# A change to a kernel

A Trainium2 kernel in raw Bass. Each change is traced through the code before it is run; then its result is given, and at the end why.

## The inputs

From the reference program:

~~~python
kernel_name = 'mk_seq_preln_d1_jaxref_r8_4f601a'
_drawn_inputs = setup_inputs
def setup_inputs(seed: int=0):
    np.random.seed(seed)
    _w = jnp.asarray
    def _L0_attn_setup():
        import jax, jax.numpy as jnp
        import numpy as np
        DIM = 128
        B, T = (4, 512)
        CAP = 10.0
        EPS_N = 1e-06
        EPS_RMS = 1e-08
        def softcap(x, a=CAP):
            return a * jnp.tanh(x / a)
        key = jax.random.key(seed)
        k1, k2 = jax.random.split(key)
        x = jax.random.normal(k1, (B, T, DIM), dtype=jnp.float32)
        W = jax.random.normal(k2, (DIM, 4 * DIM), dtype=jnp.float32) / np.sqrt(DIM)
        b = jnp.zeros((4 * DIM,), dtype=jnp.float32)
        input_bias = -jnp.ones((DIM,), dtype=jnp.float32)
        scale = jnp.ones((DIM,), dtype=jnp.float32)
        return {'x': x, 'W': W, 'b': b, 'input_bias': input_bias, 'scale': scale}
    _L0_attn_in = _L0_attn_setup()
    def _L0_ffn_setup():
        import jax, jax.numpy as jnp
        import numpy as np
        B, S, D, H, E, K, F = (1, 128, 128, 16, 8, 2, 512)
        def layernorm(x, g, b, eps=1e-05):
            m = x.mean(-1, keepdims=True)
            v = ((x - m) ** 2).mean(-1, keepdims=True)
            return (x - m) * jax.lax.rsqrt(v + eps) * g + b
        key = jax.random.key(seed)
        ks = jax.random.split(key, 8)
        n = lambda k, shape, sc: jax.random.normal(k, shape, dtype=jnp.float32) * sc
        return {'x': n(ks[0], (B, S, D), 1.0), 'w_qkv': n(ks[1], (D, 3 * D), D ** (-0.5)), 'w_o': n(ks[2], (D, D), D ** (-0.5)), 'g1': jnp.ones((D,), jnp.float32), 'b1': jnp.zeros((D,), jnp.float32), 'wg': n(ks[3], (D, E), D ** (-0.5)), 'w1': n(ks[4], (E, D, F), D ** (-0.5)), 'bb1': jnp.zeros((E, F), jnp.float32), 'w2': n(ks[5], (E, F, D), F ** (-0.5)), 'bb2': jnp.zeros((E, D), jnp.float32), 'g2': jnp.ones((D,), jnp.float32), 'b2': jnp.zeros((D,), jnp.float32)}
    _L0_ffn_in = _L0_ffn_setup()
    _d = {'L0_attn_x': _L0_attn_in['x'], 'L0_attn_W': _L0_attn_in['W'], 'L0_attn_b': _L0_attn_in['b'], 'L0_attn_input_bias': _L0_attn_in['input_bias'], 'L0_attn_scale': _L0_attn_in['scale'], 'L0_ffn_w_qkv': _L0_ffn_in['w_qkv'], 'L0_ffn_w_o': _L0_ffn_in['w_o'], 'L0_ffn_g1': _L0_ffn_in['g1'], 'L0_ffn_b1': _L0_ffn_in['b1'], 'L0_ffn_wg': _L0_ffn_in['wg'], 'L0_ffn_w1': _L0_ffn_in['w1'], 'L0_ffn_bb1': _L0_ffn_in['bb1'], 'L0_ffn_w2': _L0_ffn_in['w2'], 'L0_ffn_bb2': _L0_ffn_in['bb2'], 'L0_ffn_g2': _L0_ffn_in['g2'], 'L0_ffn_b2': _L0_ffn_in['b2']}
    _x0 = _d['L0_attn_x']
    _d['L0_attn_x'] = jax.random.normal(jax.random.fold_in(jax.random.key(seed), 1), (32, 256, 128), dtype=_x0.dtype)
    del _x0
    return _d
def setup_inputs(seed=0):
    import zlib
    import numpy as np
    out = dict(_drawn_inputs(seed))
    spreads = {'L0_attn_b': (0.0, 0.1),
     'L0_attn_input_bias': (-1.0, 0.6),
     'L0_attn_scale': (1.0, 0.2),
     'L0_ffn_g1': (1.0, 0.2),
     'L0_ffn_b1': (0.0, 0.1),
     'L0_ffn_bb1': (0.0, 0.427),
     'L0_ffn_bb2': (0.0, 0.301),
     'L0_ffn_g2': (1.0, 0.2),
     'L0_ffn_b2': (0.0, 0.1)}
    factors = {}
    for name, (base, spread) in spreads.items():
        noise = np.random.default_rng([zlib.crc32(name.encode()), seed]).standard_normal(out[name].shape)
        drawn = base * np.exp(spread * noise) if base else spread * noise
        out[name] = jnp.asarray(drawn.astype(out[name].dtype))
    for name, factor in factors.items():
        out[name] = (out[name] * factor).astype(out[name].dtype)
    return out
~~~

## The kernel

This version passes the check below. Parts that the changes do not touch are left out, as marked.

~~~python
import concourse.bass as bass
from concourse import mybir
from contextlib import ExitStack
fp32 = mybir.dt.float32
f32r = mybir.dt.float32r
bf16 = mybir.dt.bfloat16
u32 = mybir.dt.uint32
i32 = mybir.dt.int32
ALU = mybir.AluOpType
ACT = mybir.ActivationFunctionType
AX = mybir.AxisListType
P = 128
B, T, D = 32, 256, 128
NTILE = B * T // P
LN_EPS = 1e-5
# ... lines 16 to 19 left out
class Count:
    def __init__(self, base, slope=0, i=None):
        self.base, self.slope, self.i = base, slope, i
    def __add__(self, n):
        return Count(self.base + n, self.slope, self.i)
    def __sub__(self, n):
        return self + -n
    def __mul__(self, n):
        return Count(self.base * n, self.slope * n, self.i)
    __rmul__ = __mul__
    def turn(self, buffers):
        return Count(self.base // buffers, self.slope // buffers, self.i)
    def of(self, buffers):
        return self.base % buffers
    def value(self):
        return self.base if self.i is None else self.i * self.slope + self.base
    def most(self, n):
        return Count(min(self.base, n)) if self.i is None else self
    def exists(self, count):
        return self.i is not None or 0 <= self.base < count
def need(engine, sem, count):
# ... lines 41 to 43 left out
    engine.wait_ge(sem, count.value())
def need_apart(engine, met, *needs):
    needs = [(sem, count) for sem, count in needs if count.i is not None or count.base > 0]
    assert all(count.base > 0 for _, count in needs)
    values = [engine.to_reg(count.value()) if count.i is not None else count.base for _, count in needs]
# ... lines 49 to 65 stand in the diff
    ctx = ExitStack()
    with ctx:
# ... lines 68 to 74 stand in the diff
        b_col = sb("a_b_col", [P, 4])
        ib_col = sb("a_ib_col", [P, 1])
# ... lines 77 to 80 left out
        eps_ln = sb("a_eps_ln", [P, 1])
        eps_n = sb("a_eps_n", [P, 1])
        eps_rms = sb("a_eps_rms", [P, 1])
        X = sb("a_X", [P, 4, 4, D])
# ... lines 85 to 123 left out
        s_load = sem("a_load")
        s_prep = sem("a_prep")
        s_whi = sem("a_whi")
        s_x = [sem(f"a_x{k}") for k in range(4)]
# ... lines 128 to 135 left out
        s_xlo = sem("a_xlo")
# ... lines 137 to 140 left out
        s_sp = sem("a_sp_s")
        s_it = sem("a_it")
        s_in = sem("a_in")
        s_zt = sem("a_zt")
        s_ot = sem("a_ot")
# ... lines 146 to 160 left out
        s_rms = sem("a_rms")
# ... lines 162 to 177 stand in the diff
                    g = s - 2
                    need_apart(sync, (s_load, 64), (s_x1, g - 1))
                    sync.dma_start(XR[:, g.of(2)], x_t[:, bass.ds((g * 4).value(), 4), :]).then_inc(s_xr[g.of(2)], 16)
                if (s - 4).exists(GROUPS):
# ... lines 182 to 192 stand in the diff
                    g = s - 1
                    j = g.of(2)
                    need_apart(pool, (s_prep, 1), (s_it, g + 1), (s_ia, g - 1))
# ... lines 196 to 202 left out
                    nc.gpsimd.tensor_tensor(f_arg[:, :].rearrange("p (b t) -> p b t", b=2), M[:, j, :, 1:T + 1],
                                            f_sum[:, :].rearrange("p (b t) -> p b t", b=2), ALU.subtract).then_inc(s_fa, 1)
                if (s - 3).exists(GROUPS):
                    g = s - 3
                    j = g.of(2)
                    need(pool, s_y, g + 1)
# ... lines 209 to 217 stand in the diff
            def step(s):
# ... lines 219 to 266 left out
                if g.exists(GROUPS):
                    need(act, s_xt, g + 1)
                    need(act, s_g, 4 * (g - 1))
                    nc.scalar.copy(xt_hi[:, g.of(2)], ps_t[:, g.of(2)]).then_inc(s_xhi, 1)
                g = s - 3
                if g.exists(GROUPS):
# ... lines 273 to 279 left out
                    nc.scalar.activation(ln_ss[:, :], ss[:, :], ACT.Ln, bias=eps_rms[:, :], scale=1.0 / D).then_inc(s_lnss, 1)
# ... lines 281 to 289 stand in the diff
            nc.vector.memset(eps_rms[:, :], 4 * RMS_EPS).then_inc(s_prep, 1)
            nc.vector.memset(M[:, :, :, 0:1], 0.0).then_inc(s_prep, 1)
            dve.wait_ge(s_load, 64)
            nc.vector.tensor_tensor(bias_i[:, :], b_col[:, GI:GI + 1], ib_col[:, :], ALU.add).then_inc(s_prep, 1)
            dve.wait_ge(s_prep, 3)
            nc.vector.tensor_scalar(bias_i[:, :], bias_i[:, :], -1.0 / CAP, None, ALU.mult).then_inc(s_prep, 1)
            nc.vector.tensor_scalar(bias_o[:, :], b_col[:, GO:GO + 1], 0.5, None, ALU.mult).then_inc(s_prep, 1)
            dve.wait_ge(s_whi, 1)
            nc.vector.tensor_tensor(w_lo[:, :], w_f[:, :], w_hi[:, :].bitcast(fp32), ALU.subtract).then_inc(s_prep, 1)
            def step(s):
# ... lines 300 to 370 left out
                if g.exists(GROUPS):
                    need(dve, s_rms, g + 1)
                    need(dve, s_x1, g - 1)
                    for t in range(4):
                        last = nc.vector.scalar_tensor_tensor(out=Y[:, g.of(2), t, :], in0=ps_h[:, g.of(2), t * P:(t + 1) * P],
# ... lines 376 to 384 stand in the diff
                if g.exists(GROUPS):
                    need(pe, s_xn, g + 1)
                    need(pe, s_xlo, g - 1)
# ... lines 388 to 391 left out
                if g.exists(GROUPS):
                    need(pe, s_xlo, g + 1)
                    for c, freed in ((GI, s_it), (GF, s_sp), (GO, s_ot), (GZ, s_zt)):
# ... lines 395 to 398 left out
                        nc.tensor.matmul(ps_g[:, c], w_hi[:, w], xt_hi[:, g.of(2)], start=False, stop=True).then_inc(s_g, 1)
                g = s - 2
                if g.exists(GROUPS):
                    need(pe, s_h2, g + 1)
                    need(pe, s_y, g - 1)
# ... lines 404 to 410 stand in the diff
ROWS = PARTS * HD
M_ROW = ROWS
VW = 32
STEP_V = 8 * VW + HD + 1
# ... lines 415 to 420 stand in the diff
TILE = SUB * P
# ... lines 422 to 424 left out
ROW = D + 2
# ... lines 426 to 437 left out
def send_steps():
    at, s, ready = {}, 0, 0
    while ready < B:
        room = 2 if s >= B + 4 or s >= B - 8 and s % 2 == 0 else 1
        while ready < B and room and s >= LAST[BATCH_OF[ready]] + SEND_LAG:
            at.setdefault(s, []).append(ready)
            ready += 1
            room -= 1
        s += 1
# ... lines 447 to 453 stand in the diff
    ctx = ExitStack()
    with ctx:
        def sb(name, shape, dt=fp32):
# ... lines 457 to 462 stand in the diff
        wo = sb("b_wo", [P, D])
        g_b = sb("b_g", [P, 1, D])
        b_b = sb("b_b", [P, 1, D])
        eps_ln = sb("b_eps", [P, 1])
        zero_row = sb("b_zero", [HEADS, T])
        X = sb("b_X", [P, NB, 2, D])
# ... lines 469 to 477 left out
        V = sb("b_V", [P, NB, 2, 2 * STEP_V])
# ... lines 479 to 488 stand in the diff
        mv1 = sb("b_mv1", [P, 2, 2])
# ... lines 490 to 494 left out
        wg = sb("b_wg", [P, E])
# ... lines 496 to 516 left out
        base = kept["base"]
# ... lines 518 to 522 left out
        count = sb("r_count", [P, E, 1])
        base_i = sb("r_base_i", [P, E], i32)
        n_tiles = sb("r_n_tiles", [P, E])
# ... lines 526 to 535 stand in the diff
        s_fill = sem("b_fill")
        s_x = [sem(f"b_x{k}") for k in range(NB)]
# ... lines 538 to 544 left out
        s_xlo = sem("b_xlo")
# ... lines 546 to 561 left out
        s_ot = sem("b_ot")
# ... lines 563 to 576 left out
        s_rl = sem("b_rl")
        s_fillr = sem("b_fillr")
# ... lines 579 to 600 left out
        block = ctx.enter_context(nc.Block())
# ... lines 602 to 606 left out
        def by_set(w):
            return w[:, 2 * D:].rearrange("p (k s x) -> p s k x", k=2, s=2)
        def by_place(w):
            return w[:, 2 * D:].rearrange("p (s k x) -> p s k x", k=2, s=2)
        WRITES, READS = 3 * 16, 5 * 16
        FILLED = 3 + 2 * NQ
        def by_head(w, c, j):
            return w[:, c * D:(c + 1) * D].rearrange("p (g j r) -> p j r g", g=NG, j=NJ)[:, j]
        def by_dim(w, c, j):
# ... lines 616 to 631 stand in the diff
                    need(sync, s_mtc, b + 1)
                    sync.dma_start(QK[M_ROW:M_ROW + 1, n, 0:NJ].rearrange("o j g n -> o (j g) n").bitcast(fp32), mt[:, :].bitcast(fp32)).then_inc(s_mr[n], 16)
                if (s - 1).exists(B):
                    b, n = s - 1, (s - 1).of(NQ)
# ... lines 636 to 642 left out
                    if b.base < NQ:
                        sync.wait_ge(s_fill, FILLED - 2 * (NQ - 1 - n))
                    sync.dma_start(QK[M_ROW:M_ROW + 1, n, 0:NJ].rearrange("o j g n -> o (j g) n").bitcast(fp32), zero_row[:, :]).then_inc(s_qkr[n], 16)
                if (s - 1).exists(B):
                    b, n = s - 1, (s - 1).of(NQ)
                    need(sync, s_qkw[n], b.turn(NQ) * WRITES + WRITES)
# ... lines 649 to 656 stand in the diff
                    sync.wait_ge(s_fills, 1)
                    sync.dma_start(kept["g_b"][:, 0, :], dram["g2"].partition_broadcast(P)).then_inc(s_brow, 16)
                    sync.dma_start(kept["b_b"][:, 0, :], dram["b2"].partition_broadcast(P)).then_inc(s_brow, 16)
                    sync.dma_start(dram["slots"][E * REGION * TILE:, :].rearrange("(p u) d -> p u d", u=SUB), pads[:, :, :]).then_inc(s_pad, 16)
            sync.wait_ge(s_s, 12 * B)
            for e in range(E):
                sync.dma_start(kept["w2"][:, e, 0:F].rearrange("p (c d) -> p c d", c=NF), dram["w2"][e].rearrange("(c p) d -> p c d", p=P)).then_inc(s_brow, 16)
                sync.dma_start(kept["w2"][:, e, F:F + NF], dram["bb1"][e].rearrange("(c p) -> p c", p=P), allow_slow_non_contiguous=True).then_inc(s_brow, 16)
            sync.dma_start(kept["w2"][:, :, F + NF], dram["bb2"].rearrange("e d -> d e"), allow_slow_non_contiguous=True).then_inc(s_brow, 16)
# ... lines 666 to 672 left out
        def _(pool):
            nc.gpsimd.memset(zero_row[:, :], 0.0).then_inc(s_fill, 1)
            nc.gpsimd.memset(V[:, :, :, :], 0.0).then_inc(s_fill, 1)
            pool.wait_ge(s_fill, 2)
# ... lines 677 to 685 stand in the diff
            nc.gpsimd.iota(dest[:, :, :], pattern=[[P, NTILE], [B * T, TOPK]], base=0, channel_multiplier=1)
            nc.gpsimd.memset(ones_b[:, :], 1.0)
            nc.gpsimd.memset(tri[:, :], 1.0).then_inc(s_fillr, 1)
            pool.wait_ge(s_fillr, 1)
            nc.gpsimd.affine_select(out=tri[:, :], in_=tri[:, :], compare_op=ALU.is_gt, fill=0.0, base=0,
                                    pattern=[[1, P]], channel_multiplier=-1).then_inc(s_fillr, 1)
            pool.wait_ge(s_fillr, 2)
# ... lines 693 to 721 left out
            def step(s):
                c, d = s - 4, s - 6
                for g in range(NG):
                    if c.exists(B):
                        mask(c, g)
                    if g == 0 and d.exists(B):
                        r = d.of(RING)
                        need(pool, s_h0, d + 1)
                        need(pool, s_h, d)
                        nc.gpsimd.tensor_tensor(H1[:, :, :], H0[:, :, :], g_b[:, :, :].to_broadcast([P, 2, D]), ALU.mult).then_inc(s_h1, 1)
                        need(pool, s_h1, d + 1)
                        need(pool, s_sent[r], d.turn(RING) * 64)
                        nc.gpsimd.tensor_tensor(pay[:, r, :, :, 0:D], H1[:, :, :].unsqueeze(2).to_broadcast([P, 2, TOPK, D]),
                                                b_b[:, :, :].unsqueeze(1).to_broadcast([P, 2, TOPK, D]), ALU.add).then_inc(s_h, 1)
                        if d.base in LAST:
                            targets(LAST.index(d.base))
                    for c_out in SENDS.get(s.base, []):
# ... lines 739 to 757 stand in the diff
                    nc.scalar.activation(PT[:, g % 2, u], ps_s[:, (3 * g + u) % 2], ACT.Exp, scale=HD ** -0.5).then_inc(s_e, 1)
            def evac_o(b, k):
                need(act, s_pv, 4 * b + (2 * k + 2))
                need(act, s_ott, 2 * b + (k - 1))
                nc.scalar.copy(OT[:, k], ps_o[:, k]).then_inc(s_ot, 1)
            def step(s):
                n, a, b1, c, p, q, r = s, s - 1, s - 3, s - 4, s - 5, s - 6, s - 7
# ... lines 765 to 817 left out
                if routed is not None:
                    act.wait_ge(s_rank, routed + 1)
                    need(act, s_rt, Count(ROUTE_OPS * routed))
                    nc.scalar.copy(RK[:, 0:2 * BATCHES[routed] + 1].rearrange("p t e -> p (t e)"), ps_x[:, 0, 3 * P:3 * P + (2 * BATCHES[routed] + 1) * E]).then_inc(s_rk, 1)
                if c.exists(B):
                    exps(c, 3)
                if n.exists(B):
                    need(act, s_mv, n + 1)
                    need(act, s_rstd, n)
                    nc.scalar.activation(lnv[:, :], mv[:, :, 1], ACT.Ln, bias=eps_ln[:, :]).then_inc(s_lnv, 1)
# ... lines 828 to 834 stand in the diff
                    act.wait_ge(s_s, 12 * B)
                    for e in range(E):
# ... lines 837 to 848 stand in the diff
                    need(dve, s_mt, b - (NB - 1))
                    if u < 4:
                        scores, out = ps_m[:, u % 3].rearrange("p (j k) -> p j k", j=4), m_neg[:, b.of(NB), 0, u::NG]
# ... lines 852 to 854 left out
                    nc.vector.tensor_reduce(out, scores, AX.X, ALU.max, negate=True).then_inc(s_red, 1)
# ... lines 856 to 957 left out
            def step(s):
                n, a, b, b1, c, p, q = s, s - 1, s - 2, s - 3, s - 4, s - 5, s - 6
# ... lines 960 to 1028 left out
                    reduces(b, 4, 6)
                if c.exists(B):
# ... lines 1031 to 1039 stand in the diff
                        dve.wait_ge(s_w1hi, e + 1)
# ... lines 1041 to 1052 stand in the diff
                    last = nc.tensor.matmul(out[:, (t + 1) * E:].rearrange("p (t e) -> p t e", e=E), ones_b[:, :],
                                            MK[:, t:t + 1].to_broadcast([P, n - t, E]), start=False, stop=(t == n - 1), skip_group_check=True)
# ... lines 1055 to 1060 stand in the diff
                    q = 3 * g + u
                    need(pe, s_e, 12 * c + (q - 1))
                    if u == 0:
                        nc.tensor.matmul(ps_s[:, q % 2].rearrange("p (j q) -> p j q", j=NJ), QK[:, n, NJ, g, P:T], QK[:, n, 0:NJ, g, P:T],
                                         start=True, stop=True).then_inc(s_s, 1)
                    else:
                        nc.tensor.matmul(ps_s[:, q % 2].rearrange("p (j q) -> p j q", j=2), QK[:, n, NJ, g, 0:P], QK[:, n, 2 * u - 2:2 * u, g, :],
# ... lines 1068 to 1073 stand in the diff
                    need(pe, s_red, 12 * b + (u - 2))
# ... lines 1075 to 1105 left out
            def step(s):
                a, b, b1, c, p, r = s - 1, s - 2, s - 3, s - 4, s - 5, s - 7
# ... lines 1108 to 1115 left out
                    values(p, 3)
# ... lines 1117 to 1122 stand in the diff
                        last = nc.tensor.transpose(ps_x[:, 1, t * P:(t + 1) * P], XN[:, a.of(NB), t, :], ident[:, :])
# ... lines 1124 to 1163 left out
                if PP:
# ... lines 1165 to 1167 left out
                    for t in range(2):
                        last = nc.tensor.transpose(ps_x[:, 0, t * P:(t + 1) * P],
                                                   attn[:, p.of(NB), t].rearrange("p k i j r -> p (k i j r)"), ident[:, :])
                    last.then_inc(s_aT, 1)
                if C:
                    scores(c, 2, (2,))
# ... lines 1174 to 1179 stand in the diff
                        last = nc.tensor.matmul(ps_x[:, 0, T + t * E:T + (t + 1) * E], ht[:, t * P:(t + 1) * P], wg[:, :], start=True, stop=True)
# ... lines 1181 to 1209 left out
                    values(c, 2)
# ... lines 1211 to 1218 stand in the diff
        def keep(name, shape, dt=fp32):
# ... lines 1220 to 1225 stand in the diff
        past = keep("r_past", [P, SLOTS, E])
        moved = keep("r_moved", [P, SLOTS, E])
        tile_f = keep("r_tile_f", [P, 4, SLOTS])
        rest = keep("c_rest", [P, NQ * (NJ + 1) * NG * T - 3 * E * F - E * (NF + 1) - E * ROOM - 2 * SLOTS * E - 4 * SLOTS])
        kept = dict(
# ... lines 1231 to 1233 left out
            QK=QK,
# ... lines 1235 to 1242 left out
            g_b=keep("c_g", [P, 1, D]),
# ... lines 1244 to 1250 stand in the diff
    NB_E = 4
    NB_X = 8
    in_t = dram["slots"].rearrange("(t u p) d -> t p u d", u=SUB, p=P)
    ident = const["ident"]
    with ExitStack() as ctx:
        def sb(name, shape, dt=fp32):
            return ctx.enter_context(nc.sbuf_tensor(name, shape, dt))
        def sem(name):
            return ctx.enter_context(nc.semaphore(name))
        X = sb("e_X", [P, NB_X, SUB, ROW])
# ... lines 1261 to 1272 left out
        s_x = [sem(f"e_x{k}") for k in range(NB_X)]
# ... lines 1274 to 1283 left out
        s_y = sem("e_y")
        s_out = [sem(f"e_out{k}") for k in range(NB_E)]
        s_go = sem("e_go")
        block = ctx.enter_context(nc.Block())
# ... lines 1288 to 1291 left out
        def _(sync):
            sync.wait_ge(s_go, 1)
            def step(s):
                n = s.of(NB_X)
                at = sync.value_load(kept["tile_at"][0:1, bass.ds(s.value(), 1)] if s.i is not None else kept["tile_at"][0:1, s.base:s.base + 1],
                                     min_val=0, max_val=E * REGION)
                if s.i is not None or s.base >= NB_X:
                    need_apart(sync, (s_go, 1), (s_out[s.of(NB_E)], (s - NB_X).turn(NB_E) * 32 + 32))
                sync.dma_start(X[:, n], in_t[bass.ds(at, 1)].rearrange("t p u d -> p (t u) d")).then_inc(s_x[n], 16)
            steps(sync, SLOTS, 0, NB_X, step, 8)
        @block.gpsimd
        def _(pool):
            pool.wait_ge(s_go, 1)
            def step(j):
                n = j.of(NB_E)
                need_apart(pool, (s_go, 1), (s_y, j * SUB + SUB))
                for u in range(SUB):
                    nc.gpsimd.indirect_dma_start(dram["results"][:, :], bass.IndirectOffsetOnAxis(X[:, j.of(NB_X), u, D:D + 1].bitcast(u32), 0),
                                                 Y[:, n, u, :], None, bounds_check=TOPK * B * T - 1, oob_is_err=False).then_inc(s_out[n], 16)
            steps(pool, SLOTS, 0, NB_X, step, 8)
            for k in range(NB_E):
                pool.wait_ge(s_out[k], 32 * len(range(k, SLOTS, NB_E)))
        @block.scalar
        def _(act):
            def halves(s):
                need(act, s_t, s + 1)
                need(act, s_up, (s - 2) * NF + NF)
                nc.scalar.copy(x_hi[:, s.of(2)], ps_t[:, s.of(2), 0:SUB * P]).then_inc(s_hi, 1)
            def step(s):
                j = s - 1
                if j.exists(SLOTS):
                    need(act, s_dn, j + 1)
                    need(act, s_yr, j - 1)
                    nc.scalar.activation(yt[:, j.of(2)], ps_d[:, 0:SUB * P], ACT.Identity, bias=w2[:, j.of(2), F + NF:F + NF + 1]).then_inc(s_yt, 1)
                if s.exists(SLOTS):
                    n = s.of(2)
                    if s.i is None and s.base == 0:
                        halves(s)
                    for c in range(NF):
                        need(act, s_up, s * NF + (c + 1))
                        nc.scalar.activation(h1[:, n, c], ps_1[:, c, 0:SUB * P], ACT.Gelu_apprx_tanh, bias=w2[:, n, F + c:F + c + 1]).then_inc(s_g, 1)
                if (s + 1).exists(SLOTS):
                    halves(s + 1)
            steps(act, SLOTS, 1, NB_X, step, 8)
        @block.vector
        def _(dve):
            nc.vector.memset(X[:, 0, 0, 0:1], 0.0).then_inc(s_go, 1)
            dve.wait_ge(s_go, 1)
            def weights(s):
                n = s.of(2)
                e = expert(dve, s)
                need_apart(dve, (s_go, 1), (s_up, (s - 2) * NF + NF), (s_yt, s - 1))
                nc.vector.tensor_copy(w1[:, n].rearrange("p h f -> p (h f)"), kept["w1"][:, bass.ds(e, 1)].rearrange("p e h f -> p (e h f)").bitcast(fp32))
                nc.vector.tensor_copy(w2[:, n], kept["w2"][:, bass.ds(e, 1), :].rearrange("p e f -> p (e f)")).then_inc(s_w, 1)
            def low(s):
                need(dve, s_hi, s + 1)
                nc.vector.tensor_tensor(x_lo[:, s.of(2)], ps_t[:, s.of(2), 0:SUB * P], x_hi[:, s.of(2)].bitcast(fp32), ALU.subtract).then_inc(s_lo, 1)
            def step(s):
                if s.i is None and s.base == 0:
                    weights(s)
                    low(s)
                if (s + 1).exists(SLOTS):
                    weights(s + 1)
                j = s - 1
                if j.exists(SLOTS):
                    n, m = j.of(NB_E), j.of(NB_X)
                    need_apart(dve, (s_go, 1), (s_y, j * SUB))
                    for u in range(SUB):
                        nc.vector.tensor_scalar(XW[:, u, :], X[:, m, u, 0:D], X[:, m, u, D + 1:D + 2], None, ALU.mult).then_inc(s_xw, 1)
                    need_apart(dve, (s_go, 1), (s_yr, j + 1), (s_out[n], j.turn(NB_E) * 32), (s_xw, j * SUB + SUB))
                    for u in range(SUB):
                        nc.vector.scalar_tensor_tensor(out=Y[:, n, u, :], in0=ps_y[:, u * D:(u + 1) * D], scalar=X[:, m, u, D + 1:D + 2], in1=XW[:, u, :],
                                                       op0=ALU.mult, op1=ALU.add).then_inc(s_y, 1)
                if (s + 1).exists(SLOTS):
                    low(s + 1)
            steps(dve, SLOTS, 1, NB_X, step, 8)
        @block.tensor
        def _(pe):
# ... lines 1370 to 1381 left out
            def step(s):
# ... lines 1383 to 1405 left out
def combine(nc, dram, kept):
    GROUPS = NTILE // 4
    NB_F = 4
# ... lines 1409 to 1411 left out
    with ExitStack() as ctx:
        def sb(name, shape, dt=fp32):
            return ctx.enter_context(nc.sbuf_tensor(name, shape, dt))
        def sem(name):
            return ctx.enter_context(nc.semaphore(name))
        G = sb("f_G", [P, NB_F, TOPK, 4, D])
        X = sb("f_X", [P, NB_F, 4, D])
# ... lines 1419 to 1428 left out
        s_x = [sem(f"f_x{k}") for k in range(NB_F)]
# ... lines 1430 to 1440 left out
        s_out = [sem(f"f_out{k}") for k in range(3)]
        block = ctx.enter_context(nc.Block())
        @block.sync
        def _(sync):
            for g in range(GROUPS):
                n = g % NB_F
                if g >= NB_F:
                    sync.wait_ge(s_xb, g - NB_F + 1)
                    sync.wait_ge(s_a, g - NB_F + 1)
                sync.dma_start(X[:, n], x1_t[:, 4 * g:4 * g + 4, :]).then_inc(s_x[n], 16)
                for k in range(TOPK):
                    sync.dma_start(G[:, n, k], r_t[:, k, 4 * g:4 * g + 4, :]).then_inc(s_g[n], 16)
        @block.gpsimd
        def _(pool):
            for g in range(GROUPS):
                n = g % NB_F
                pool.wait_ge(s_x[n], 16 * (g // NB_F) + 16)
                if g >= 2:
                    pool.wait_ge(s_y3, g - 1)
                nc.gpsimd.tensor_tensor(XB[:, g % 2], X[:, n], kept["b_b"][:, :, :].to_broadcast([P, 4, D]), ALU.add).then_inc(s_xb, 1)
        @block.scalar
        def _(act):
# ... lines 1463 to 1491 left out
        def _(dve):
# ... lines 1493 to 1521 left out
                nc.vector.tensor_tensor(Y1[:, m], Y0[:, m], kept["g_b"][:, :, :].to_broadcast([P, 4, D]), ALU.mult).then_inc(s_y1, 1)
# ... lines 1523 to 1535 left out
def constants(nc, ctx, dram):
# ... lines 1537 to 1540 left out
    with nc.Block() as block:
        @block.gpsimd
        def _(pool):
            nc.gpsimd.memset(ident[:, :], 0.0)
            nc.gpsimd.memset(ident_b[:, :], 0.0)
            nc.gpsimd.memset(mask_b[:, :, :], 0.0).then_inc(s_zero, 1)
            pool.wait_ge(s_zero, 1)
            for m in (ident, ident_b):
                nc.gpsimd.affine_select(out=m[:, :], in_=m[:, :], compare_op=ALU.not_equal, fill=1.0, base=0,
                                        pattern=[[-1, P]], channel_multiplier=1)
            nc.gpsimd.affine_select(out=mask_b[:, :, :], in_=mask_b[:, :, :], compare_op=ALU.is_ge, fill=NEG, base=0,
# ... lines 1552 to 1564 stand in the diff
    dram["slots"] = nc.dram_tensor("slots", ((E * REGION + 1) * TILE, ROW), fp32).ap()
# ... lines 1566 to 1573 stand in the diff
    "L0_ffn_w_qkv": "w_qkv", "L0_ffn_w_o": "w_o", "L0_ffn_g1": "g1", "L0_ffn_b1": "b1", "L0_ffn_wg": "wg",
# ... lines 1575 to 1581 left out
    arrays, dram = {}, {}
# ... lines 1583 to 1585 left out
        dram[short] = nc.dram_tensor(f"in_{name}_dram", a.shape, mybir.dt.from_np(a.dtype), kind="ExternalInput").ap()
# ... lines 1587 to 1590 left out
~~~

## The check

Each version is built for the chip and then run in the instruction-level simulator with its race detector on. The run must end, and the outputs must be finite and agree with the reference within bounds. A version can fail by a data race, a semaphore race, a deadlock, NaN or inf, wrong values, a read of memory that it has not written, or a refusal by the build. The simulator fills memory that was never written with NaN and refuses most reads of bytes that still belong to an earlier tile.

## Change 1, to the kernel above

~~~diff
--- before.py
+++ after.py
@@ -49,17 +49,22 @@
     engine.wait_ge(*met)
     for (sem, _), value in zip(needs, values):
         engine.wait_ge(sem, value)
-def steps(engine, count, lag, unroll, step, first):
+def steps(engine, count, lag, unroll, step, first, early=None, late=None):
     rounds = (count - first) // unroll
     for s in range(first):
         step(Count(s))
+        if early and s == 0:
+            early()
     with engine.Fori(0, rounds) as i:
         for k in range(unroll):
             step(Count(first + k, unroll, i))
     for s in range(first + rounds * unroll, count + lag):
         step(Count(s))
+        if late and s >= count:
+            late(s - count)
 def recurrent_layer(nc, dram, const):
     GROUPS = NTILE // 4
+    sems = ExitStack()
     x_t = dram["x"].rearrange("b (h p) d -> p (b h) d", p=P)
     x1_t = dram["x1"].rearrange("(t p) d -> p t d", p=P)
     ident = const["ident"]
@@ -68,7 +73,10 @@
         def sb(name, shape, dt=fp32):
             return ctx.enter_context(nc.sbuf_tensor(name, shape, dt))
         def sem(name):
-            return ctx.enter_context(nc.semaphore(name))
+            every.append(sems.enter_context(nc.semaphore(name)))
+            return every[-1]
+        every = []
+        sb("a_held", [P, HELD * (NJ + 1) * NG * T])
         w_f = sb("a_w_f", [P, 4 * D])
         w_hi = sb("a_w_hi", [P, 4 * D], f32r)
         w_lo = sb("a_w_lo", [P, 4 * D], f32r)
@@ -162,16 +170,17 @@
         s_y = sem("a_y")
         s_x1 = sem("a_x1_s")
         s_out = [sem(f"a_out{k}") for k in range(2)]
-        block = ctx.enter_context(nc.Block())
-        @block.sync
-        def _(sync):
+        def on_sync(sync, early, late):
+            sync.dma_start(X[:, 0], x_t[:, 0:4, :]).then_inc(s_x[0], 16)
             sync.dma_start(w_f[:, :], dram["W"]).then_inc(s_load, 16)
             sync.dma_start(b_col[:, :], dram["b"].rearrange("(c p) -> p c", p=P), allow_slow_non_contiguous=True).then_inc(s_load, 16)
             sync.dma_start(ib_col[:, :], dram["input_bias"].rearrange("(p a) -> p a", a=1), allow_slow_non_contiguous=True).then_inc(s_load, 16)
             sync.dma_start(scale_b[:, :], dram["scale"].partition_broadcast(P)).then_inc(s_load, 16)
-            sync.wait_ge(s_load, 64)
             def step(s):
-                if s.exists(GROUPS):
+                if s.i is None and s.base < 3:
+                    if s.base:
+                        sync.dma_start(X[:, s.base], x_t[:, 4 * s.base:4 * s.base + 4, :]).then_inc(s_x[s.base], 16)
+                elif s.exists(GROUPS):
                     need_apart(sync, (s_load, 64), (s_xn, s - 3))
                     sync.dma_start(X[:, s.of(4)], x_t[:, bass.ds((s * 4).value(), 4), :]).then_inc(s_x[s.of(4)], 16)
                 if (s - 2).exists(GROUPS):
@@ -182,11 +191,8 @@
                     g = s - 4
                     need_apart(sync, (s_load, 64), (s_x1, g + 1))
                     sync.dma_start(x1_t[:, bass.ds((g * 4).value(), 4), :], X1[:, g.of(2)]).then_inc(s_out[g.of(2)], 16)
-            steps(sync, GROUPS, 4, 4, step, 8)
-            for k in range(2):
-                sync.wait_ge(s_out[k], 16 * GROUPS // 2)
-        @block.gpsimd
-        def _(pool):
+            steps(sync, GROUPS, 4, 4, step, 8, early, late)
+        def on_pool(pool, early, late):
             pool.wait_ge(s_prep, 1)
             def step(s):
                 if (s - 1).exists(GROUPS):
@@ -209,9 +215,9 @@
                     need(pool, s_xr[j], g.turn(2) * 16 + 16)
                     need(pool, s_out[j], g.turn(2) * 16)
                     nc.gpsimd.tensor_tensor(X1[:, j], Y[:, j], XR[:, j], ALU.add).then_inc(s_x1, 1)
-            steps(pool, GROUPS, 3, 4, step, 8)
-        @block.scalar
-        def _(act):
+            steps(pool, GROUPS, 3, 4, step, 8, early, late)
+        def on_scalar(act, early, late):
+            act.preload_act_table_set("natural_log_exp_and_others")
             act.wait_ge(s_load, 64)
             act.wait_ge(s_prep, 5)
             nc.scalar.copy(w_hi[:, :], w_f[:, :]).then_inc(s_whi, 1)
@@ -281,9 +287,8 @@
                     need(act, s_lnss, g + 1)
                     need(act, s_y, g)
                     nc.scalar.activation(r_rms[:, :], ln_ss[:, :], ACT.Exp, scale=-0.5).then_inc(s_rms, 1)
-            steps(act, GROUPS, 3, 4, step, 8)
-        @block.vector
-        def _(dve):
+            steps(act, GROUPS, 3, 4, step, 8, early, late)
+        def on_vector(dve, early, late):
             nc.vector.memset(one_col[:, :], 1.0)
             nc.vector.memset(eps_ln[:, :], LN_EPS)
             nc.vector.memset(eps_n[:, :], N_EPS)
@@ -376,9 +381,8 @@
                                                               scalar=r_rms[:, t:t + 1], in1=scale_b[:, :],
                                                               op0=ALU.mult, op1=ALU.mult)
                     last.then_inc(s_y, 1)
-            steps(dve, GROUPS, 3, 4, step, 8)
-        @block.tensor
-        def _(pe):
+            steps(dve, GROUPS, 3, 4, step, 8, early, late)
+        def on_tensor(pe, early, late):
             pe.wait_ge(s_prep, 6)
             def step(s):
                 g = s - 0
@@ -404,7 +408,22 @@
                     for t in range(4):
                         last = nc.tensor.transpose(ps_h[:, g.of(2), t * P:(t + 1) * P], H2[:, g.of(2), t * P:(t + 1) * P], ident[:, :])
                     last.then_inc(s_ht, 1)
-            steps(pe, GROUPS, 2, 4, step, 8)
+            steps(pe, GROUPS, 2, 4, step, 8, early, late)
+        def stored(engine, g):
+            engine.wait_ge(s_out[g % 2], 16 * (g // 2) + 16)
+        def rows_read(pe):
+            pe.wait_ge(s_xlo, GROUPS)
+        def gates_read(pe):
+            for freed in (s_it, s_sp, s_ot, s_zt):
+                pe.wait_ge(freed, GROUPS)
+        def all_read(pe):
+            pe.wait_ge(s_y, GROUPS)
+        def clear(pool):
+            ids = sorted(s.num for s in every)
+            assert ids == list(range(ids[0], ids[-1] + 1))
+            pool.sem_clear(range(ids[0], ids[-1] + 1))
+        return dict(clear=clear, sems=sems, sync=on_sync, pool=on_pool, scalar=on_scalar, vector=on_vector, tensor=on_tensor, groups=GROUPS,
+                    stored=stored, rows_read=rows_read, gates_read=gates_read, all_read=all_read)
 HEADS, HD = 16, 8
 NG, NJ = 4, 4
 PARTS = 3
@@ -415,6 +434,7 @@
 NEG = -1e30
 NB = 5
 NQ = 4
+HELD = 2
 E, TOPK, F = 8, 2, 512
 NF = F // P
 SUB = 2
@@ -447,7 +467,7 @@
     return at
 SENDS = send_steps()
 STEPS_B = max(SENDS) + 1
-def attention(nc, dram, const, kept):
+def attention(nc, dram, const, kept, rec_part):
     x1_t = dram["x1"].rearrange("(b t p) d -> b p t d", p=P, t=2)
     scr = dram["qk_scr"]
     ident, ident_b, mask_b = const["ident"], const["ident_b"], const["mask_b"]
@@ -457,6 +477,9 @@
             return ctx.enter_context(nc.sbuf_tensor(name, shape, dt))
         def sem(name):
             return ctx.enter_context(nc.semaphore(name))
+        PT = sb("b_PT", [P, 2, 3, 512])
+        OT = sb("b_OT", [P, 2, T])
+        attn = sb("b_attn", [P, NB, 2, 2, 2, NJ, HD])
         w_f = sb("b_w_f", [P, 3 * D])
         w_hi = sb("b_w_hi", [P, 3 * D], f32r)
         w_lo = sb("b_w_lo", [P, 3 * D], f32r)
@@ -479,10 +502,7 @@
         QK = kept["QK"]
         m_neg = sb("b_m_neg", [P, NB, 2, HEADS])
         mt = sb("b_mt", [HEADS, T], f32r)
-        PT = sb("b_PT", [P, 2, 3, 512])
-        OT = sb("b_OT", [P, 2, T])
         rec = sb("b_rec", [P, 2, NJ, 2])
-        attn = sb("b_attn", [P, NB, 2, 2, 2, NJ, HD])
         at = sb("b_at", [P, T])
         R = sb("b_R", [P, 2, D])
         stats1 = sb("b_stats1", [P, 2, 6])
@@ -526,10 +546,10 @@
         ends = sb("r_ends", [P, E])
         skip = sb("r_skip", [P, 1, E])
         full, past, moved, tile_f = kept["full"], kept["past"], kept["moved"], kept["tile_f"]
-        ps_s = ctx.enter_context(nc.psum_tensor("b_ps_s", [P, 2, 512], fp32))
+        ps_x = ctx.enter_context(nc.psum_tensor("b_ps_x", [P, 2, 512], fp32))
         ps_m = ctx.enter_context(nc.psum_tensor("b_ps_m", [P, 3, 512], fp32))
         ps_o = ctx.enter_context(nc.psum_tensor("b_ps_o", [P, 2, T], fp32))
-        ps_x = ctx.enter_context(nc.psum_tensor("b_ps_x", [P, 2, 512], fp32))
+        ps_s = ctx.enter_context(nc.psum_tensor("b_ps_s", [P, 2, 512], fp32))
         s_load = sem("b_load")
         s_whi = sem("b_whi")
         s_prep = sem("b_prep")
@@ -616,16 +636,17 @@
             return w[:, c * D:(c + 1) * D].rearrange("p (r j g) -> p j r g", g=NG, j=NJ)[:, j]
         @block.sync
         def _(sync):
-            sync.dma_start(w_f[:, :], dram["w_qkv"]).then_inc(s_load, 16)
-            sync.dma_start(wo[:, :], dram["w_o"]).then_inc(s_load, 16)
-            sync.dma_start(g_b[:, 0, :], dram["g1"].partition_broadcast(P)).then_inc(s_load, 16)
-            sync.dma_start(b_b[:, 0, :], dram["b1"].partition_broadcast(P)).then_inc(s_load, 16)
-            sync.dma_start(wg[:, :], dram["wg"]).then_inc(s_rl, 16)
-            sync.wait_ge(s_load, 64)
+            def early():
+                sync.dma_start(w_f[:, :], dram["w_qkv"]).then_inc(s_load, 16)
+                sync.dma_start(wo[:, :], dram["w_o"]).then_inc(s_load, 16)
+                sync.dma_start(g_b[:, 0, :], dram["g1"].partition_broadcast(P)).then_inc(s_load, 16)
+                sync.dma_start(b_b[:, 0, :], dram["b1"].partition_broadcast(P)).then_inc(s_load, 16)
+                sync.dma_start(wg[:, :], dram["wg"]).then_inc(s_rl, 16)
             def step(s):
                 if s.exists(B):
                     b, n = s, s.of(NB)
                     need_apart(sync, (s_load, 64), (s_xn, b - (NB - 1)))
+                    rec_part["stored"](sync, b.base // 2)
                     sync.dma_start(X[:, n], x1_t[bass.ds(b.value(), 1)].rearrange("b p t d -> p (b t) d")).then_inc(s_x[n], 16)
                 if (s - 3).exists(B):
                     b, n = s - 3, (s - 3).of(NQ)
@@ -649,8 +670,11 @@
                     rows = scr[n].rearrange("(a s) (r j g) n -> j (s r) a (g n)", a=2, g=NG, j=NJ)
                     for j in range(NJ):
                         sync.dma_start(QK[32 * j:32 * j + ROWS, n, j:NJ + 1:NJ - j].rearrange("p a g n -> p a (g n)").bitcast(fp32), rows[j]).then_inc(s_qkr[n], 16)
-            for s in range(STEPS_B):
+            rec_part["sync"](sync, early, lambda k: step(Count(k)))
+            for s in range(4, STEPS_B):
                 step(Count(s))
+                if s == 8:
+                    sync.wait_ge(s_fill, FILLED)
                 if 8 <= s < 8 + E:
                     sync.dma_start(kept["w1_f"][:, s - 8, :], dram["w1"][s - 8]).then_inc(s_w1, 16)
                 if s == 20:
@@ -677,9 +701,15 @@
             for n in range(NB):
                 last = nc.gpsimd.memset(v_data[:, n, :, :, :, HD:HD + 1], 1.0)
             last.then_inc(s_fill, 1)
-            for n in range(NQ):
-                nc.gpsimd.memset(QK[:, n, 0:NJ].bitcast(fp32), 0.0).then_inc(s_fill, 1)
-                nc.gpsimd.memset(QK[:, n, NJ].bitcast(fp32), 1.0).then_inc(s_fill, 1)
+            def open_qk(first, last):
+                for n in range(first, last):
+                    nc.gpsimd.memset(QK[:, n, 0:NJ].bitcast(fp32), 0.0).then_inc(s_fill, 1)
+                    nc.gpsimd.memset(QK[:, n, NJ].bitcast(fp32), 1.0).then_inc(s_fill, 1)
+            open_qk(0, HELD)
+            rec_part["pool"](pool, None, None)
+            rec_part["stored"](pool, rec_part["groups"] - 2)
+            rec_part["stored"](pool, rec_part["groups"] - 1)
+            open_qk(HELD, NQ)
             pool.wait_ge(s_fill, FILLED)
             nc.gpsimd.iota(rev[:, 0, :], pattern=[[-1, E]], base=E, channel_multiplier=0, allow_small_or_imprecise_dtypes=True)
             nc.gpsimd.iota(base[:, 0, :], pattern=[[REGION * TILE, E]], base=0, channel_multiplier=0, allow_small_or_imprecise_dtypes=True)
@@ -739,19 +769,23 @@
                         send(c_out, g // 2, g % 2)
             for s in range(STEPS_B):
                 step(Count(s))
+                if s == B + 3:
+                    rec_part["clear"](pool)
             for r in range(RING):
                 pool.wait_ge(s_sent[r], 64 * len(range(r, B, RING)))
         @block.scalar
         def _(act):
-            act.preload_act_table_set("natural_log_exp_and_others")
-            act.wait_ge(s_load, 64)
-            for c in range(2):
-                for j in range(NJ):
-                    nc.scalar.copy(by_dim(w_hi, c, j), by_head(w_f, c, j))
-            nc.scalar.copy(by_place(w_hi), by_set(w_f)).then_inc(s_whi, 1)
-            act.wait_ge(s_fill, 3)
-            act.wait_ge(s_prep, 1)
+            def early():
+                act.wait_ge(s_load, 64)
+                for c in range(2):
+                    for j in range(NJ):
+                        nc.scalar.copy(by_dim(w_hi, c, j), by_head(w_f, c, j))
+                nc.scalar.copy(by_place(w_hi), by_set(w_f)).then_inc(s_whi, 1)
+                act.wait_ge(s_fill, 3)
+                act.wait_ge(s_prep, 1)
             def exps(b, g):
+                if b.base == 0 and g == 0:
+                    act.wait_ge(s_fill, FILLED)
                 for u in range(3):
                     need(act, s_s, 12 * b + (3 * g + u + 1))
                     need(act, s_pv, 4 * b + (g - 1))
@@ -828,7 +862,8 @@
                     need(act, s_lnv, n + 1)
                     need(act, s_xn, n)
                     nc.scalar.activation(rstd[:, :], lnv[:, :], ACT.Exp, scale=-0.5).then_inc(s_rstd, 1)
-            for s in range(STEPS_B):
+            rec_part["scalar"](act, early, lambda k: step(Count(k)))
+            for s in range(3, STEPS_B):
                 step(Count(s))
                 if s == B + 4:
                     act.wait_ge(s_w1, 16 * E)
@@ -837,12 +872,13 @@
                         nc.scalar.copy(kept["w1"][:, e, 0, :], kept["w1_f"][:, e, :]).then_inc(s_w1hi, 1)
         @block.vector
         def _(dve):
-            nc.vector.memset(eps_ln[:, :], LN_EPS).then_inc(s_prep, 1)
-            dve.wait_ge(s_whi, 1)
-            for c in range(2):
-                for j in range(NJ):
-                    nc.vector.tensor_tensor(by_dim(w_lo, c, j), by_head(w_f, c, j), by_dim(w_hi, c, j).bitcast(fp32), ALU.subtract)
-            nc.vector.tensor_tensor(by_place(w_lo), by_set(w_f), by_place(w_hi).bitcast(fp32), ALU.subtract).then_inc(s_prep, 1)
+            def early():
+                nc.vector.memset(eps_ln[:, :], LN_EPS).then_inc(s_prep, 1)
+                dve.wait_ge(s_whi, 1)
+                for c in range(2):
+                    for j in range(NJ):
+                        nc.vector.tensor_tensor(by_dim(w_lo, c, j), by_head(w_f, c, j), by_dim(w_hi, c, j).bitcast(fp32), ALU.subtract)
+                nc.vector.tensor_tensor(by_place(w_lo), by_set(w_f), by_place(w_hi).bitcast(fp32), ALU.subtract).then_inc(s_prep, 1)
             def reduces(b, first, last):
                 for u in range(first, last):
                     need(dve, s_b, 12 * b + (u + 1))
@@ -1031,9 +1067,11 @@
                     norm_o(c, 0)
                 if routed is not None:
                     route_slots(routed)
-            nc.vector.memset(kept["eps_ln"][:, :], LN_EPS)
-            for s in range(STEPS_B):
+            rec_part["vector"](dve, early, lambda k: step(Count(k)))
+            for s in range(3, STEPS_B):
                 step(Count(s))
+                if s == B:
+                    nc.vector.memset(kept["eps_ln"][:, :], LN_EPS)
                 if s == LAST[-1] + ROUTE_LAG:
                     tables()
                     for e in range(E):
@@ -1041,12 +1079,10 @@
                         nc.vector.tensor_tensor(kept["w1"][:, e, 1, :], kept["w1_f"][:, e, :], kept["w1"][:, e, 0, :].bitcast(fp32), ALU.subtract)
         @block.tensor
         def _(pe):
-            pe.wait_ge(s_prep, 2)
-            pe.wait_ge(s_rl, 16)
-            pe.wait_ge(s_fillr, 2)
             def ranks(q):
                 n = 2 * BATCHES[q]
                 out = ps_x[:, 0, 3 * P:3 * P + (n + 1) * E]
+                pe.wait_ge(s_fillr, 2)
                 pe.wait_ge(s_mk, q + 1)
                 nc.tensor.matmul(out[:, 0:n * E], tri[:, :], MK[:, 0:n].rearrange("p t e -> p (t e)"), start=True, stop=False, skip_group_check=True)
                 for t in range(n):
@@ -1055,6 +1091,8 @@
                 last.then_inc(s_rank, 1)
             def scores(c, g, units):
                 n = c.of(NQ)
+                if c.base == 0 and g == 0 and 0 in units:
+                    rec_part["all_read"](pe)
                 if g == 0 and 0 in units:
                     need(pe, s_mr[n], c.turn(NQ) * 16 + 16)
                 for u in units:
@@ -1068,6 +1106,8 @@
                                          start=True, stop=True).then_inc(s_s, 1)
             def maxima(b, first, last):
                 n = b.of(NQ)
+                if b.base == 0 and first == 0:
+                    rec_part["gates_read"](pe)
                 if first == 0:
                     need(pe, s_qkr[n], b.turn(NQ) * READS + READS)
                 for u in range(first, last):
@@ -1117,6 +1157,9 @@
                 if B1:
                     maxima(b1, 8, 10)
                 if A:
+                    if a.base == 0:
+                        rec_part["rows_read"](pe)
+                        pe.wait_ge(s_prep, 2)
                     need(pe, s_xn, a + 1)
                     need(pe, s_att, 2 * p + 1)
                     for t in range(2):
@@ -1174,6 +1217,8 @@
                 if C:
                     values(c, 1)
                 if RR:
+                    if r.base == 0:
+                        pe.wait_ge(s_rl, 16)
                     need(pe, s_htc, r + 1)
                     need(pe, s_mtc, (b1 + 1).most(B))
                     for t in range(2):
@@ -1211,8 +1256,10 @@
                 if C:
                     need(pe, s_vc, (a + 1).most(B))
                     o_rows(c, 0)
-            for s in range(STEPS_B):
+            rec_part["tensor"](pe, None, lambda k: step(Count(k)))
+            for s in range(2, STEPS_B):
                 step(Count(s))
+        rec_part["sems"].close()
 def experts(nc, dram, const):
     route = ExitStack()
     with route:
@@ -1220,6 +1267,7 @@
             return route.enter_context(nc.sbuf_tensor(name, shape, dt))
         with nc.sbuf_tensor("c_QK", [P, NQ, NJ + 1, NG, T], f32r) as QK:
             pass
+        rec_part = recurrent_layer(nc, dram, const)
         w1 = keep("c_w1s", [P, E, 2, F], f32r)
         w2 = keep("c_w2", [P, E, F + NF + 1])
         full = keep("r_full", [P, E, ROOM])
@@ -1244,7 +1292,7 @@
             b_b=keep("c_b", [P, 1, D]),
             eps_ln=keep("c_eps", [P, 1]),
         )
-        attention(nc, dram, const, kept)
+        attention(nc, dram, const, kept, rec_part)
         run_experts(nc, dram, const, kept)
         combine(nc, dram, kept)
 def run_experts(nc, dram, const, kept):
@@ -1552,13 +1600,6 @@
                                     pattern=[[0, 4], [-1, P]], channel_multiplier=1).then_inc(s_zero, 1)
             pool.wait_ge(s_zero, 2)
     return dict(ident=ident, ident_b=ident_b, mask_b=mask_b)
-def clear_released(nc):
-    ids = sorted(nc.released_uncleared_semaphores)
-    assert ids == list(range(ids[0], ids[-1] + 1))
-    with nc.Block() as block:
-        @block.gpsimd
-        def _(pool):
-            pool.sem_clear(range(ids[0], ids[-1] + 1))
 def build(nc, dram):
     dram["x1"] = nc.dram_tensor("x1", (B * T, D), fp32).ap()
     dram["qk_scr"] = nc.dram_tensor("qk_scr", (NQ, 2 * PARTS, P, T), fp32).ap()
@@ -1566,8 +1607,6 @@
     dram["results"] = nc.dram_tensor("results", (TOPK * B * T, D), fp32).ap()
     with ExitStack() as ctx:
         const = constants(nc, ctx, dram)
-        recurrent_layer(nc, dram, const)
-        clear_released(nc)
         experts(nc, dram, const)
 _INS = {
     "L0_attn_x": "x", "L0_attn_W": "W", "L0_attn_b": "b", "L0_attn_input_bias": "input_bias", "L0_attn_scale": "scale",
~~~

### Trace

1. The diff in order.
- `steps` gains `early` (after step 0) and `late` (after steps `s >= count`).
- The recurrent layer no longer opens a block. It returns functions per engine, allocates `a_held`, and takes its semaphores from `sems`, which stays open.
- `on_sync` loads `X[:, 0..2]` without a wait and drops its `s_load` wait and its final `s_out` waits. The table preload moves.
- Helpers `stored`, `rows_read`, `gates_read`, `all_read`, `clear` appear; `HELD = 2`.
- In attention, `PT`, `OT`, `attn` come first, and `ps_x` and `ps_s` swap places.
- Sync, scalar, vector and tensor run the recurrent part with attention steps 0..3, 0..2, 0..2, 0..1 as `late`.
- Pool fills QK 0..1, runs the recurrent part, then fills QK 2..3, and clears at `B + 3`.
- `eps_ln` of `kept` is set at `s == B`. The waits for `s_prep`, `s_rl`, `s_fillr` move. `clear_released` goes.

2. Trip counts. GROUPS = 64/4 = 16, `first` = 8, unroll 4, so two rounds cover 8..15. Sync's tail is 16..19, giving `late(0..3)`, then `range(4, ...)`. Scalar and vector: 16..18, `late(0..2)`, then 3. Tensor: 16..17, `late(0..1)`, then 2. No attention step is skipped or repeated.

3. First loads. `X[:, 0]` is issued before the steps, then slots 1 and 2 at s = 1, 2. At s = 3 `need_apart` drops the zero count and loads slot 3. At s = 4 it asks `s_xn >= 1` for slot 0. Each `s_x[k]` still gets 16 per use. The removed `s_load` wait in sync guarded no reader: scalar keeps `act.wait_ge(s_load, 64)` and vector its own.

4. x1 through DRAM. Can attention read rows before they land? A group is 4 tiles, 512 rows, that is two batches. `stored(sync, b.base // 2)` waits for `16 * (g // 2) + 16` on `s_out[g % 2]`. Batch 31: g = 15, 128, the last of eight stores on that semaphore. Pool waits for `s_out[j]` at `g.turn(2) * 16` before refilling `X1[:, j]`, so one store per semaphore is in flight and the value is unambiguous. The full multiple of 16 is what the Trainium skill asks for in DMA: Bandwidth & Descriptors.

5. Deadlock in the mixed tail. Sync at 17 loads XR for group 15 and stores group 13, then enters attention step 1, which may block on evacuations of batch 0. Pool's last add (group 15) needs `s_xr` of 15 and `s_out[1] >= 112`, seven stores (1..13): both already issued. Only stores 14 and 15 remain behind sync, and no recurrent compute waits for them. Store 15 is issued at 19, before attention step 3, which is the first printed use of QK slot 2 (b = s - 1 = 2, fill 9). Pool reaches that fill after stores 14 and 15. Slots 0 and 1 need fills 5 and 7, reached before pool enters the recurrent part.

6. Compute engines in the tail. Tensor's step 17 waits for `s_h2 = 16`, vector's recurrent work preceding its attention step 1; its attention step 0 needs only X of batch 0. Vector's last Y needs `s_ht` from tensor's 17 and `s_x1 >= 14`, which pool supplies. Tensor's attention step 2 waits for batch 0's QK reads, issued in sync's attention step 1, itself fed by attention step 1 elsewhere. No cycle among printed waits.

7. `early`. Scalar waits `s_load >= 64` (sync's `early`), `s_fill >= 3` (pool, ahead of its recurrent work) and `s_prep >= 1`, which vector posts first in its `early`; vector then waits `s_whi`, posted before scalar's `s_fill` wait. This closes provided vector's step 0 needs nothing of scalar's step 1; those lines are left out.

8. PSUM. New order: `ps_x` 2 banks, `ps_m` 3, `ps_o` 1 ([2, 256] is 2 KiB), `ps_s` 2; 8 in all. The recurrent layer's indexes suggest `ps_t` 2, `ps_g` 4, `ps_h` 2; the declarations are left out. On that order `ps_x` meets `ps_t`, guarded by `s_xlo` 16, vector's read following scalar's. `ps_m` and `ps_o` meet `ps_g`, guarded by the four `freed` counts at 16. `ps_s` meets `ps_h`, guarded by `s_y` 16. The printed first writers carry the guards: the transpose after `rows_read`, `maxima(0, 0..)`, `scores(0, 0)`. Projection outputs are not printed; by then tensor has also passed `s_h2 = 16`, behind the gate reads.

9. SBUF overlap. `a_held` is 10240 floats, 40960 bytes, exactly QK slots 0 and 1, at the address QK had. QK is 81920 bytes. Slots 2 and 3 lie over recurrent buffers; `open_qk(HELD, NQ)` follows both last stores, which follow every X1 add and thus all recurrent reads. `PT` is first written in `exps(0, 0)` after `s_fill >= FILLED` = 11, posted by the last QK memset. `OT` and `attn` follow `s_pv`, hence those exponentials. `w1_f` loads at s = 8 follow the same fill. `g_b`, `b_b` loads are at 20 or later, `eps_ln` at 32.

10. Is what starts early, from `b_w_f` on, beyond the recurrent buffers? At least 81920 + 1024 + 12288 + 2048 + 5120 = 102400 bytes stand before it, so recurrent buffers beyond `a_held` may take at least 61440, more if `w1_f` lies before them. Their sizes are mostly unprinted, so this total cannot be formed. Moving `PT`, `OT`, `attn` to the front enlarges that room.

11. Clear. Pool clears after step 35. The latest wait on a recurrent semaphore is sync's `stored` for batch 31 at its step 31, in order before the load of that batch. Pool's step 35 runs `mask(31, g)`, work on exponentials derived from that load, so the clear follows. The other engines' waits sit at attention step 4 or before. Final increments were consumed through Y, X1 and the stores. Attention's own semaphores have different numbers because `sems` is still open; it closes after the engines' parts, before the block is left, and later reuse of the cleared numbers finds zeros. The assertion on contiguous ids needs consecutive allocation, as the previous one did. Whether the builder accepts a clear made before release is not shown, nor is the semaphore total.

12. Moved tensor waits. `s_prep >= 2` precedes the first projection and covers `wo` through scalar's `s_load`. `s_rl` precedes the first `wg` use; `s_fillr >= 2` stands in `ranks` before `tri`. No printed use comes earlier.

13. Weighing. No certain fault is found. The riskiest new access is the early attention writes beside live recurrent buffers; QK and `PT` are closed by `rec_part["stored"](pool, rec_part["groups"] - 1)` and `act.wait_ge(s_fill, FILLED)`. What remains is the unprinted layout (a race if it does not fit) and semaphore bookkeeping in the builder. The forecast is a pass.

Verdict before the run: it passes the check (chance of passing: 75 in 100).

### Result

The version passed the check. It also gave the right result on a Trainium2 chip.

## Why change 1 passed

A near version failed with a semaphore race:

~~~text
SemaphoreRace: Pool (I-1907) clears semaphore 145:a_out0 from 128 to 0 and is not ordered after SP (I-579)'s wait for it >= 80, which this update can make false again: on hardware the wait may pass before that, after it, or never.
~~~

From that version to this one:

~~~diff
--- before.py
+++ after.py
@@ -770,5 +770,5 @@
             for s in range(STEPS_B):
                 step(Count(s))
-                if s == B // 2:
+                if s == B + 3:
                     rec_part["clear"](pool)
             for r in range(RING):
~~~

The easiest place to break was the semaphore clear. It used to stand in its own block, after the recurrent block. Now it runs on the pool queue inside attention, while sync still calls `rec_part["stored"](sync, b.base // 2)` before every batch load, up to batch 31.

The near version cleared at `s == B // 2`, that is after pool's step 16. The message names the clear of `a_out0` from 128 to 0 and SP's wait for >= 80. 128 is eight even-group stores of 16. 80 is `16 * (g // 2) + 16` for g = 8, so the wait likely belongs to batch 16 or 17. Pool's step 16 masks batch 12 (`c = s - 4`), and no printed line there follows sync's load of batch 17. A late wait could meet a cleared count and never pass.

With `if s == B + 3:` the clear follows step 35, where `mask(c, g)` works on batch 31. That batch's data comes from a load issued after the last `stored` wait, so every sync wait on these semaphores is already behind. The waits inside `mask` are not printed, so that link is likely rather than read.

The deciding rule comes from the message: a clear must be ordered after each wait that it can make false again.

The trace in hindsight. Step 11 decided it: it named the latest wait (batch 31), the pool step (35) and the mask that links them, which is what the near version lacked. Step 4 closed the x1 read through DRAM and step 9 the QK and `PT` overlap.

The recount agrees: QK 81920 bytes, `a_held` 40960, room 61440, fills 5, 7, 9 and 11.

Steps that rested on left-out lines include 7 (vector's step 0), 8 (the recurrent PSUM layout), 10 (buffer sizes), and 11 for the inside of `mask`. The result settles these doubts for this version: the layout raised no race, the builder took a clear made before release, and the semaphores fitted. The chip run also gave the right result.

To carry over. When a semaphore clear moves from its own block into a stage that overlaps the old one, list the last wait on each cleared semaphore on every engine, and find the data dependency that puts the clear after it.
